# Contraction split of the rotated-query latent matmuls in `latent_q`, cross-attention pair phase

A Trainium2 kernel in raw Bass, reviewed for correctness before it was run.

## The reference

~~~python
import numpy as np
import jax
import jax.numpy as jnp
def _softmax(x, axis=-1):
    return jax.nn.softmax(x, axis=axis)
def _gelu(x):
    return jax.nn.gelu(x, approximate=True)
def _silu(x):
    return jax.nn.silu(x)
def _sigmoid(x):
    return jax.nn.sigmoid(x)
def _layernorm(x, axis=-1, eps=1e-05):
    m = jnp.mean(x, axis=axis, keepdims=True)
    v = jnp.var(x, axis=axis, keepdims=True)
    return (x - m) / jnp.sqrt(v + eps)
def _scatter_add(tgt, idx, src, axis=0):
    return tgt.at[idx].add(src)
def _segment_sum(src, seg, n):
    return jax.ops.segment_sum(src, seg, n)
kernel_name = 'mk_decoder_postln_d1_seqx_r8_951b7f'
def setup_inputs(seed: int=0):
    np.random.seed(seed)
    _w = jnp.asarray
    def _rec_inputs():
        import jax
        import jax.numpy as jnp
        _rk = jax.random.key(seed)
        x = -0.0002928 + 1 * jax.random.normal(jax.random.fold_in(_rk, 1), (32, 64, 256), jnp.float32)
        _lenS = 64 - jax.random.randint(jax.random.fold_in(_rk, 7), (32,), 0, max(1, 64 // 4) + 1, jnp.int32)
        _lenS2 = 64 - jax.random.randint(jax.random.fold_in(_rk, 8), (32,), 0, max(1, 64 // 4) + 1, jnp.int32)
        _ctx_512P = jax.random.normal(jax.random.fold_in(_rk, 11), (32, 16, 64), jnp.float32)
        _ctx_512c = jax.random.dirichlet(jax.random.fold_in(_rk, 511), 0.3 * jnp.ones((16,), jnp.float32), (32, 64))
        _ctx_512t = jnp.einsum('bsk,bkd->bsd', _ctx_512c, _ctx_512P)
        _ctx_512t = _ctx_512t * jax.lax.rsqrt(jnp.mean(jnp.square(_ctx_512t)) + 1e-12) * 0.953939
        ctx_512 = 0.000227908 + 0.99994 * (_ctx_512t + 0.3 * jax.random.normal(jax.random.fold_in(_rk, 611), (32, 64, 64), jnp.float32))
        return (x, ctx_512)
    x, ctx_512 = _rec_inputs()
    def _L0_attn_setup():
        import jax, jax.numpy as jnp
        import numpy as np
        B, N, D, BS = (2, 512, 256, 32)
        def rms_norm(x):
            eps = jnp.asarray(jnp.finfo(x.dtype).eps, x.dtype)
            return x * jax.lax.rsqrt(jnp.mean(x * x, axis=-1, keepdims=True) + eps)
        def la_kernel(q, k, v, bs):
            b, n, d = q.shape
            T = n // bs
            qc = q.reshape(b, T, bs, d).transpose(1, 0, 2, 3)
            kc = k.reshape(b, T, bs, d).transpose(1, 0, 2, 3)
            vc = v.reshape(b, T, bs, d).transpose(1, 0, 2, 3)
            mask = jnp.tril(jnp.ones((bs, bs), q.dtype))
            def step(kv, qkv):
                qt, kt, vt = qkv
                s = jnp.einsum('bid,bjd->bij', qt, kt) * mask
                ot = jnp.einsum('bij,bjd->bid', s, vt) + jnp.einsum('bid,bde->bie', qt, kv)
                kv = kv + jnp.einsum('bjd,bje->bde', kt, vt)
                return (kv, ot)
            kv0 = jnp.zeros((b, d, d), q.dtype)
            _, o = jax.lax.scan(step, kv0, (qc, kc, vc))
            return o.transpose(1, 0, 2, 3).reshape(b, n, d)
        key = jax.random.key(seed)
        ks = jax.random.split(key, 6)
        scale = 0.02
        x = jax.random.normal(ks[0], (B, N, D), jnp.float32)
        Wq = jax.random.normal(ks[1], (D, D), jnp.float32) * scale
        Wk = jax.random.normal(ks[2], (D, D), jnp.float32) * scale
        Wv = jax.random.normal(ks[3], (D, D), jnp.float32) * scale
        Wg = jax.random.normal(ks[4], (D, D), jnp.float32) * scale
        Wp = jax.random.normal(ks[5], (D, D), jnp.float32) * scale
        return {'x': x, 'Wq': Wq, 'Wk': Wk, 'Wv': Wv, 'Wg': Wg, 'Wp': Wp}
    _L0_attn_all = _L0_attn_setup()
    _L0_attn_in = {k: v for k, v in _L0_attn_all.items() if k in ('Wq', 'Wk', 'Wv', 'Wg', 'Wp')}
    del _L0_attn_all
    def _L0_xattn_setup():
        import jax, jax.numpy as jnp
        import numpy as np
        B, S, L = (2, 128, 128)
        DIM_Q, H, K, D_C, D_CQ, R = (256, 16, 128, 64, 192, 64)
        def _rope_tables(length, dim):
            inv = 1.0 / 10000.0 ** (jnp.arange(0, dim, 2, dtype=jnp.float32) / dim)
            f = jnp.arange(length, dtype=jnp.float32)[:, None] * inv[None, :]
            sin = jnp.repeat(jnp.sin(f), 2, axis=-1)
            cos = jnp.repeat(jnp.cos(f), 2, axis=-1)
            return (sin, cos)
        def _rotate_half(x):
            half = x.shape[-1] // 2
            return jnp.concatenate([-x[..., half:], x[..., :half]], axis=-1)
        def _apply_rope(x, sin, cos):
            return x * cos + _rotate_half(x) * sin
        key = jax.random.key(seed)
        ks = jax.random.split(key, 8)
        return {'hidden_q': jax.random.normal(ks[0], (B, S, DIM_Q), jnp.float32), 'kv_c': jax.random.normal(ks[1], (B, L, D_C), jnp.float32), 'Wq': jax.random.normal(ks[2], (H * K, DIM_Q), jnp.float32) / np.sqrt(DIM_Q).astype(np.float32), 'w_kc_q': jax.random.normal(ks[3], (H, K, D_CQ), jnp.float32) / np.sqrt(K).astype(np.float32), 'w_kc_kv': jax.random.normal(ks[4], (H, K, D_C), jnp.float32) / np.sqrt(K).astype(np.float32), 'W_qr': jax.random.normal(ks[5], (H, D_CQ, R), jnp.float32) / np.float32(np.sqrt(D_CQ) * np.sqrt(R)), 'W_kr': jax.random.normal(ks[6], (H, D_C, R), jnp.float32) / np.sqrt(D_C).astype(np.float32), 'Wo': jax.random.normal(ks[7], (DIM_Q, H * K), jnp.float32) / np.sqrt(H * K).astype(np.float32)}
    _L0_xattn_all = _L0_xattn_setup()
    _L0_xattn_in = {k: v for k, v in _L0_xattn_all.items() if k in ('Wq', 'w_kc_q', 'w_kc_kv', 'W_qr', 'W_kr', 'Wo')}
    del _L0_xattn_all
    def _L0_ffn_setup():
        import jax
        import jax.numpy as jnp
        import numpy as np
        NUM_EXPERTS = 32
        HIDDEN = 256
        INTER = 96
        TOP_K = 8
        TAU = 0.05
        BATCH, SEQ = (2, 128)
        key = jax.random.key(seed)
        k1, k2, k3, k4 = jax.random.split(key, 4)
        return {'hidden_states': jax.random.normal(k1, (BATCH, SEQ, HIDDEN), dtype=jnp.float32), 'gate_weight': jax.random.normal(k2, (NUM_EXPERTS, HIDDEN), dtype=jnp.float32) * 0.02, 'gate_up_proj': jax.random.normal(k3, (NUM_EXPERTS, 2 * INTER, HIDDEN), dtype=jnp.float32) * 0.02, 'down_proj': jax.random.normal(k4, (NUM_EXPERTS, HIDDEN, INTER), dtype=jnp.float32) * 0.02, 'layer_alpha': jnp.array(1.0, dtype=jnp.float32)}
    _L0_ffn_all = _L0_ffn_setup()
    _L0_ffn_in = {k: v for k, v in _L0_ffn_all.items() if k in ('gate_weight', 'gate_up_proj', 'down_proj', 'layer_alpha')}
    del _L0_ffn_all
    return {'x': x, 'ctx_512': ctx_512, 'L0_attn_Wq': _L0_attn_in['Wq'], 'L0_attn_Wk': _L0_attn_in['Wk'], 'L0_attn_Wv': _L0_attn_in['Wv'], 'L0_attn_Wg': _L0_attn_in['Wg'], 'L0_attn_Wp': _L0_attn_in['Wp'], 'L0_xattn_Wq': _L0_xattn_in['Wq'], 'L0_xattn_w_kc_q': _L0_xattn_in['w_kc_q'], 'L0_xattn_w_kc_kv': _L0_xattn_in['w_kc_kv'], 'L0_xattn_W_qr': _L0_xattn_in['W_qr'], 'L0_xattn_W_kr': _L0_xattn_in['W_kr'], 'L0_xattn_Wo': _L0_xattn_in['Wo'], 'L0_ffn_gate_weight': _L0_ffn_in['gate_weight'], 'L0_ffn_gate_up_proj': _L0_ffn_in['gate_up_proj'], 'L0_ffn_down_proj': _L0_ffn_in['down_proj'], 'L0_ffn_layer_alpha': _L0_ffn_in['layer_alpha']}
def reference(x, ctx_512, L0_attn_Wq, L0_attn_Wk, L0_attn_Wv, L0_attn_Wg, L0_attn_Wp, L0_xattn_Wq, L0_xattn_w_kc_q, L0_xattn_w_kc_kv, L0_xattn_W_qr, L0_xattn_W_kr, L0_xattn_Wo, L0_ffn_gate_weight, L0_ffn_gate_up_proj, L0_ffn_down_proj, L0_ffn_layer_alpha):
    import jax
    import jax.numpy as jnp
    def _L0_attn_ref(x, Wq, Wk, Wv, Wg, Wp):
        import jax, jax.numpy as jnp
        import numpy as np
        B, N, D, BS = (2, 512, 256, 32)
        def rms_norm(x):
            eps = jnp.asarray(jnp.finfo(x.dtype).eps, x.dtype)
            return x * jax.lax.rsqrt(jnp.mean(x * x, axis=-1, keepdims=True) + eps)
        def la_kernel(q, k, v, bs):
            b, n, d = q.shape
            T = n // bs
            qc = q.reshape(b, T, bs, d).transpose(1, 0, 2, 3)
            kc = k.reshape(b, T, bs, d).transpose(1, 0, 2, 3)
            vc = v.reshape(b, T, bs, d).transpose(1, 0, 2, 3)
            mask = jnp.tril(jnp.ones((bs, bs), q.dtype))
            def step(kv, qkv):
                qt, kt, vt = qkv
                s = jnp.einsum('bid,bjd->bij', qt, kt) * mask
                ot = jnp.einsum('bij,bjd->bid', s, vt) + jnp.einsum('bid,bde->bie', qt, kv)
                kv = kv + jnp.einsum('bjd,bje->bde', kt, vt)
                return (kv, ot)
            kv0 = jnp.zeros((b, d, d), q.dtype)
            _, o = jax.lax.scan(step, kv0, (qc, kc, vc))
            return o.transpose(1, 0, 2, 3).reshape(b, n, d)
        xn = rms_norm(x)
        q = jax.nn.silu(jnp.einsum('bnd,od->bno', xn, Wq))
        k = jax.nn.silu(jnp.einsum('bnd,od->bno', xn, Wk))
        v = jax.nn.silu(jnp.einsum('bnd,od->bno', xn, Wv))
        g = jax.nn.sigmoid(jnp.einsum('bnd,od->bno', xn, Wg))
        o = la_kernel(q, k, v, BS) * g
        return jnp.einsum('bnd,od->bno', o, Wp)
    def _L0_xattn_ref(hidden_q, kv_c, Wq, w_kc_q, w_kc_kv, W_qr, W_kr, Wo):
        import jax, jax.numpy as jnp
        import numpy as np
        B, S, L = (2, 128, 128)
        DIM_Q, H, K, D_C, D_CQ, R = (256, 16, 128, 64, 192, 64)
        def _rope_tables(length, dim):
            inv = 1.0 / 10000.0 ** (jnp.arange(0, dim, 2, dtype=jnp.float32) / dim)
            f = jnp.arange(length, dtype=jnp.float32)[:, None] * inv[None, :]
            sin = jnp.repeat(jnp.sin(f), 2, axis=-1)
            cos = jnp.repeat(jnp.cos(f), 2, axis=-1)
            return (sin, cos)
        def _rotate_half(x):
            half = x.shape[-1] // 2
            return jnp.concatenate([-x[..., half:], x[..., :half]], axis=-1)
        def _apply_rope(x, sin, cos):
            return x * cos + _rotate_half(x) * sin
        Bv, Sv, _ = hidden_q.shape
        _, Lv, _ = kv_c.shape
        q_hk = (hidden_q @ Wq.T).reshape(Bv, Sv, H, K)
        q_big = jnp.einsum('bshk,hkq->bshq', q_hk, w_kc_q)
        sin_q, cos_q = _rope_tables(Sv, D_CQ)
        q_big = _apply_rope(q_big, sin_q[None, :, None, :], cos_q[None, :, None, :])
        sin_k, cos_k = _rope_tables(Lv, D_C)
        kv_r = _apply_rope(kv_c, sin_k[None], cos_k[None])
        q_r = jnp.einsum('bshq,hqr->bhsr', q_big, W_qr)
        k_r = jnp.einsum('bld,hdr->bhlr', kv_r, W_kr)
        scores = jnp.einsum('bhsr,bhlr->bhsl', q_r, k_r)
        attn = jax.nn.softmax(scores, axis=-1)
        ctx_c = jnp.einsum('bhsl,bld->bhsd', attn, kv_r)
        ctx_lat = jnp.einsum('bhsd,hkd->bhsk', ctx_c, w_kc_kv)
        ctx = ctx_lat.transpose(0, 2, 1, 3).reshape(Bv, Sv, H * K)
        return ctx @ Wo.T
    def _L0_ffn_ref(hidden_states, gate_weight, gate_up_proj, down_proj, layer_alpha):
        import jax
        import jax.numpy as jnp
        import numpy as np
        NUM_EXPERTS = 32
        HIDDEN = 256
        INTER = 96
        TOP_K = 8
        TAU = 0.05
        BATCH, SEQ = (2, 128)
        B, S, H = hidden_states.shape
        x = hidden_states.reshape(-1, H)
        T = x.shape[0]
        logits = x @ gate_weight.T
        probs = jax.nn.softmax(logits.astype(jnp.float32), axis=-1).astype(logits.dtype)
        topv, topi = jax.lax.top_k(probs, TOP_K)
        topv = topv / jnp.clip(topv.sum(axis=-1, keepdims=True), 1e-12)
        scaled = topv * layer_alpha.astype(topv.dtype)
        active = scaled >= TAU
        empty = ~jnp.any(active, axis=-1)
        fallback = jnp.arange(TOP_K)[None, :] == jnp.argmax(scaled, axis=-1)[:, None]
        active = active | empty[:, None] & fallback
        routing_weights = topv * active.astype(topv.dtype)
        routing_weights = routing_weights / jnp.clip(routing_weights.sum(axis=-1, keepdims=True), 1e-12)
        combine = jnp.zeros((T, NUM_EXPERTS), dtype=x.dtype)
        combine = combine.at[jnp.arange(T)[:, None], topi].add(routing_weights)
        def expert_step(acc, xs):
            w_gu, w_d, c_e = xs
            gu = x @ w_gu.T
            g, u = jnp.split(gu, 2, axis=-1)
            h = jax.nn.silu(g) * u
            acc = acc + h @ w_d.T * c_e[:, None]
            return (acc, None)
        out, _ = jax.lax.scan(expert_step, jnp.zeros_like(x), (gate_up_proj, down_proj, combine.T))
        return out.reshape(B, S, H)
    x = _layernorm(x + _L0_attn_ref(x, L0_attn_Wq, L0_attn_Wk, L0_attn_Wv, L0_attn_Wg, L0_attn_Wp), axis=-1)
    x = _layernorm(x + _L0_xattn_ref(x, ctx_512, L0_xattn_Wq, L0_xattn_w_kc_q, L0_xattn_w_kc_kv, L0_xattn_W_qr, L0_xattn_W_kr, L0_xattn_Wo), axis=-1)
    x = _layernorm(x + _L0_ffn_ref(x, L0_ffn_gate_weight, L0_ffn_gate_up_proj, L0_ffn_down_proj, L0_ffn_layer_alpha), axis=-1)
    return x
_drawn_inputs = setup_inputs
def setup_inputs(seed=0):
    import zlib
    import numpy as np
    out = dict(_drawn_inputs(seed))
    spreads = {}
    factors = {'L0_attn_Wg': 4.041,
     'L0_ffn_gate_weight': 8.0,
     'L0_ffn_gate_up_proj': 8.0,
     'L0_ffn_down_proj': 8.0}
    for name, (base, spread) in spreads.items():
        noise = np.random.default_rng([zlib.crc32(name.encode()), seed]).standard_normal(out[name].shape)
        drawn = base * np.exp(spread * noise) if base else spread * noise
        out[name] = jnp.asarray(drawn.astype(out[name].dtype))
    for name, factor in factors.items():
        out[name] = (out[name] * factor).astype(out[name].dtype)
    return out
~~~

## The kernel before

This version passed the check below.

Parts that the change does not touch are left out, as marked.

~~~python
from contextlib import ExitStack
import numpy as np
import concourse.bass as bass
from concourse import mybir
F32 = mybir.dt.float32
F32R = mybir.dt.float32r
I32 = mybir.dt.int32
ALU = mybir.AluOpType
ACT = mybir.ActivationFunctionType
AX = mybir.AxisListType.X
P = 128
D = 256
KC = D // P
SEQ = 64
TOKENS = 32 * SEQ
TILES = 4
BT = TILES * P
BLOCKS = TOKENS // BT
SEQS = BT // SEQ
PAIRS = 8
DC = 64
DQ = 192
HALF = DQ // 2
EXPERTS = 32
INTER = 96
TOPK = 8
TAU = 0.05
GROUP = 4
ROWS = GROUP * INTER // P
SHARE = INTER // ROWS
GROUPS = EXPERTS // GROUP
GW = GROUP * INTER
LN_EPS = 1e-5
RMS_EPS = float(np.finfo(np.float32).eps)
RSQRT_SEED = 1597463007.0
def build(nc, a, out, c_dram):
    ctx = ExitStack()
    sb = lambda stack, name, shape, dt=F32: stack.enter_context(nc.sbuf_tensor(name, shape, dt))
    sem = lambda name: ctx.enter_context(nc.semaphore(name))
# ... lines 40 to 47 left out
    a_lo = sb(att, "a_lo", [P, KC, PAIRS, 3 * P], F32R)
    m_w = sb(att, "m_w", [P, PAIRS, 4 * DC])
    ropeq = sb(att, "ropeq", [P, 6, SEQ])
    ropek = sb(att, "ropek", [P, 2, DC])
    mask = sb(att, "mask", [P, P])
    wp = sb(att, "wp", [P, KC, D])
# ... lines 54 to 60 left out
    u_w = sb(att, "u_w", [P, PAIRS, D])
    roped = sb(att, "roped", [P, 2, 4, BT])
    kv = sb(att, "kv", [P, SEQS, DC])
    kt = sb(att, "kt", [P, SEQS, DC])
    bd = sb(att, "bd", [P, SEQS, P])
    bdT = sb(att, "bdT", [P, SEQS, P])
# ... lines 67 to 86 left out
    e = prod[:, 0:4, :].rearrange("p (k a) n -> p k (a n)", k=2)
    flat = roped[:, :, :, :].rearrange("p a b n -> p (a b n)")
    at = flat[:, 0:2048].rearrange("p (k r s) -> p k r s", k=2, s=P)
    ct = flat[:, 2048:3072].rearrange("p (r s) -> p r s", s=P)
# ... lines 91 to 97 left out
    raw_w = [w.rearrange("p (c n) -> p c n", n=D)
             for w in (prod[:, 2, :], prod[:, 3, :], roped[:, 1, 2, :], roped[:, 1, 3, :])]
    att.close()
    ffn = ExitStack()
# ... lines 102 to 121 left out
    GU = KC * 2 * GW
# ... lines 123 to 128 left out
    ps = ctx.enter_context(nc.psum_tensor("ps", [P, 8, 512], F32))
    bank = lambda i: ps[:, i, :]
    KV_BANKS = (3, 5)
    FIRST_KV_BANKS = (4, 5)
    LOGITS = ps[:, 5, 0:TILES * EXPERTS]
    m_bank = lambda g, h: 4 + (g + h) % 2
    q_bank = lambda p, h: (6 if p < PAIRS - 1 else 2, 7)[h]
    LAST_LOGITS = ps[:, 4, 0:TILES * EXPERTS]
    s_ident, s_tables = sem("ident_loaded"), sem("tables_loaded")
# ... lines 138 to 183 left out
    class Own:
# ... lines 185 to 190 left out
        def need(self, n=None):
            self.eng.wait_ge(self.s, self.n if n is None else n)
        def restart(self):
            self.need()
# ... lines 195 to 200 left out
    def rsqrt(dve, own, value, y, t, half=None):
        own.need()
        own.step(dve.tensor_scalar(y.bitcast(I32), value.bitcast(I32), -0.5, RSQRT_SEED, ALU.mult, ALU.add))
        for _ in range(3):
            own.need()
            if half is not None:
                own.step(dve.scalar_tensor_tensor(out=t, in0=y, scalar=half, in1=y, op0=ALU.mult, op1=ALU.mult))
            else:
                own.step(dve.tensor_tensor(t, y, y, ALU.mult))
                own.need()
# ... lines 211 to 213 left out
    STEPS = 2 * BLOCKS * ROWS
    NB = 2 * BLOCKS
    FIRST_ORDER = ((0, 0), (0, 1), (0, 2), (1, 0), (1, 1), (0, 3), (1, 2), (1, 3))
    LAST_ORDER = ((0, 0), (0, 1), (0, 2), (1, 0), (1, 1), (1, 2), (0, 3), (1, 3))
    def turn_of(nb, first, last=False):
        return FIRST_ORDER[nb] if first else LAST_ORDER[nb] if last else (nb // BLOCKS % 2, nb % BLOCKS)
    def place(k, first, last=False):
        return (*turn_of(k // ROWS, first, last), k % ROWS)
    cols = lambda n: slice(n * BT, (n + 1) * BT)
    def over_groups(eng, body):
        body(0, True, False)
# ... lines 225 to 227 left out
    C_BANKS = (6, 7, 5, 4)
    def turn_c(pe, n):
        if n == LAST:
            pe.wait_ge(s_c, BLOCKS)
        else:
            pe.wait_ge(s_kept, 32 * LAST + 1)
        for t in range(TILES):
            src = rt[:, 3, t, :] if n == LAST else c_all[:, TILES * n + t, :]
            mm = pe.transpose(ps[0:EXPERTS, C_BANKS[n], t * P:(t + 1) * P], src, ident[:])
        mm.then_inc(s_ctp, 1)
# ... lines 238 to 241 left out
    def y_hi_out(act, n):
        src = x2T[:] if n == LAST else x2T_all[:, :, cols(n)]
        if n == LAST:
            act.wait_ge(s_x2T, 4 * BLOCKS)
        else:
            act.wait_ge(s_q, 24 * BLOCKS)
            act.wait_ge(s_kept, 32 * LAST + 1)
        act.activation(y_hi[:, :, cols(n)], src, ACT.Copy).then_inc(s_yhi, 1)
    def y_lo_out(pool, n):
        src = x2T[:] if n == LAST else x2T_all[:, :, cols(n)]
        pool.wait_ge(s_yhi, n + 1)
        for m in range(KC):
            ins = pool.tensor_tensor(y_lo[:, m, cols(n)], src[:, m], y_hi[:, m, cols(n)].bitcast(F32), ALU.subtract)
        ins.then_inc(s_ylo, 1)
    def f_hi_out(act, w, part):
        s = slice(part * 768, (part + 1) * 768)
        act.activation(f_hi[:, w, s], f_raw[:, w, s], ACT.Copy).then_inc(s_fhi, 1)
    F_PARTS = 6
    f_hi_step = lambda w, first, last: (20 if first else 14) if w == 0 else 2 if last else 4
    f_lo_step = lambda w, last: 15 if w == 0 else 3 if last else 5
    def f_lo_part(eng, w, g, part):
        eng.wait_ge(s_fhi, g * 3 + part // 2 + 1)
        s = slice(part * 384, (part + 1) * 384)
        ins = eng.tensor_tensor(f_lo[:, w, s], f_raw[:, w, s], f_hi[:, w, s].bitcast(F32), ALU.subtract)
        if part == F_PARTS - 1:
# ... lines 267 to 276 left out
    FINAL_BANKS = (4, 4, 4, 0)
    POOL_STEPS = range(14, 22)
    TURN_OUT_STEPS, STATS_STEPS, SCALE_STEPS, APPLY_STEPS = (15, 18, 21), (15, 18, 22), (16, 19, 23), (17, 20)
# ... lines 280 to 282 left out
    def ffn_scalar(act, x2T_out):
        def body(it, first, last):
# ... lines 285 to 290 left out
            for k in range(STEPS):
# ... lines 292 to 313 left out
                if 0 <= part < 3 and not last:
                    if part == 0:
                        act.wait_ge(s_fload[0], it * 32 + 64)
                        act.wait_ge(s_d, base + (6 if first else 4) * ROWS)
                    f_hi_out(act, 0, part)
                if last and k in APPLY_STEPS:
# ... lines 320 to 324 left out
        def final_apply(n):
            y = final_sum(n)
            act.wait_ge(s_scale, n + 1)
            for t in range(2 if n == LAST else TILES):
                act.activation(res[:, n, t], y[:, t], ACT.Identity, bias=fscale[:, n, 1, t:t + 1],
                               scale=fscale[:, n, 0, t:t + 1]).then_inc(s_res, 1)
# ... lines 331 to 339 left out
    def ffn_sync(sp, keep_x2):
# ... lines 341 to 370 left out
        for n in range(BLOCKS):
            if n == LAST:
# ... lines 373 to 375 left out
                sp.dma_start(out[n, :, 0:2], res[:, n, 0:2]).then_inc(s_out, 16)
            else:
                sp.wait_ge(s_res, TILES * (n + 1))
                sp.dma_start(out[n], res[:, n]).then_inc(s_out, 16)
        sp.wait_ge(s_out, 16 * (BLOCKS + 1))
    def ffn_vector(dve, own, residual2, norm2, shift_logits, route):
        dve.sem_inc(s_acc, 1)
        def final_norm(n, part):
            y = final_sum(n)
            own.need()
            if part == 0:
                for t in range(TILES):
                    dve.wait_ge(s_ft, n + 1 + (n == LAST and t >= 2))
                    own.step(dve.bn_stats(fst[:, t, :], y[:, t]))
            else:
                for t in range(TILES):
                    own.step(dve.bn_aggr(fmv[:, t, :], fst[:, t, :]))
# ... lines 393 to 399 left out
        def body(it, first, last):
# ... lines 401 to 403 left out
            def accumulate(nb):
# ... lines 405 to 408 left out
                dve.wait_ge(s_acc, it * NB + nb + 1)
                halves = 2 if last and nb == NB - 1 else 1
                for i in range(halves):
                    s = slice(i * BT // halves, (i + 1) * BT // halves)
                    a = acc[:, :, n * BT + s.start:n * BT + s.stop]
                    dve.tensor_tensor(a, a, ps[:, 6:8, s], ALU.add).then_inc(s_acc, 1)
# ... lines 415 to 530 left out
    LAST = BLOCKS - 1
# ... lines 532 to 584 left out
    def _(pool):
        pool.memset(bd[:, :, :], 0.0).then_inc(s_zero, 1)
        pool.wait_ge(s_const, 3 * 16)
        pool.wait_ge(s_zero, 1)
        cosk = ropek[:, 0, :].unsqueeze(1).broadcast_to((P, SEQS, DC))
        def rope_kv(b):
            pool.wait_ge(s_kv, 32 * b + 32)
# ... lines 592 to 596 left out
        def diagonal(b):
            pool.wait_ge(s_kprod, 3 * b + 3)
            for h in range(2):
                r = slice(64 * h, 64 * h + 64)
                if h:
                    pool.wait_ge(s_bd, 2 * b + 1)
# ... lines 603 to 607 left out
        def pairs(b, later, following):
            if later:
                pool.wait_ge(s_uo, 4 * b)
            for p in range(PAIRS):
                for k in range(2):
                    pool.wait_ge(s_rp, 24 * b + 3 * p + k + 1)
                    if p >= 2 and k == 0:
                        pool.wait_ge(s_qr, 8 * b + p - 1)
                    pool.tensor_tensor(roped[:, p % 2, k], prod[:, 2 * k], prod[:, 2 * k + 1], ALU.add)\
                        .then_inc(s_rope, 1)
        def cross(b, following):
            if following:
                rope_kv(b + 1)
                pool.wait_ge(s_seqfree, b + 1)
                diagonal(b + 1)
            else:
                for n in range(LAST):
                    y_lo_out(pool, n)
                    for part in range(F_PARTS if n == 0 else 0):
                        f_lo_part(pool, 0, 0, part)
        over_blocks(linear, pairs, cross)
        ffn_pool(pool)
    @block.scalar
    def _(act):
# ... lines 632 to 647 left out
        def bdT_out(b, i):
            act.wait_ge(s_bdt, 2 * b + i + 1)
            f = KV_BANKS[i] if b else FIRST_KV_BANKS[i]
            act.activation(bdT[:, 4 * i:4 * i + 4, :].rearrange("p s n -> p (s n)"), bank(f), ACT.Copy)\
                .then_inc(s_bdT, 1)
# ... lines 653 to 656 left out
        def linear(b):
# ... lines 658 to 668 left out
            for g in range(PAIRS // 2):
                act.wait_ge(s_mps, g + 1)
                act.activation(m_w[0:64, 2 * g:2 * g + 2, :],
                               ps[0:64, m_bank(g, 0), :].rearrange("p (r n) -> p r n", r=2), ACT.Copy).then_inc(s_m, 1)
            for i in range(2, 8):
# ... lines 674 to 684 left out
        def pairs(b, later, following):
            act.wait_ge(s_x1, 4 * b + 4)
            if later:
                x2T_out(b - 1, 2, 5)
            else:
                act.activation(x1[:], xn[:], ACT.Copy).then_inc(s_x1c, 1)
            for p in range(PAIRS):
                act.wait_ge(s_qr, 8 * b + p + 1)
                if p < PAIRS - 1:
                    act.activation(lq[:, p].rearrange("p (h n) -> p h n", h=2), ps[:, 6:8, 0:256], ACT.Copy)\
                        .then_inc(s_lq, 1)
                else:
                    act.activation(lq[:, p, 0:256], ps[:, q_bank(p, 0), 0:256], ACT.Copy)
                    act.activation(lq[:, p, 256:512], ps[:, q_bank(p, 1), 0:256], ACT.Copy).then_inc(s_lq, 1)
                if later and p == 0:
                    x2T_out(b - 1, 3, 2)
# ... lines 701 to 707 left out
        def cross(b, following):
# ... lines 709 to 724 left out
            if following:
# ... lines 726 to 752 left out
                bdT_out(n, 1)
            else:
                for m in range(LAST):
                    cT_out(act, m)
# ... lines 757 to 778 left out
    def _(dve):
        own = Own(dve, s_own_v)
        bc = lambda x, n: x.unsqueeze(2).broadcast_to((P, x.shape[1], n))
        def norm_rows(src, t0, n, s_done):
# ... lines 783 to 790 left out
            if n == 1:
                own.step(dve.tensor_scalar(half, mv[:, t0:t0 + n, 1], LN_EPS, -0.5, ALU.add, ALU.mult))
            rsqrt(dve, own, val, y, w, half if n == 1 else None)
            own.need()
            for t in range(t0, t0 + n):
# ... lines 796 to 835 left out
        def linear(b):
# ... lines 837 to 848 left out
            for g in range(PAIRS // 2):
                dve.wait_ge(s_mps, g + 1)
                dve.tensor_scalar(m_w[64:P, 2 * g:2 * g + 2, :],
                                  ps[64:P, m_bank(g, 1), :].rearrange("p (r n) -> p r n", r=2), 1.0, None, ALU.mult)\
                    .then_inc(s_m2, 1)
# ... lines 854 to 881 left out
        def pairs(b, later, following):
            own.need()
            for p in range(PAIRS):
# ... lines 885 to 887 left out
                for k in range(3):
                    if k < 2:
# ... lines 890 to 893 left out
                        times(prod[:, 2 * k + 1], f + 1 - k, 2 * k + 1).then_inc(s_rp, 1)
                    else:
                        if p >= 2:
                            dve.wait_ge(s_qr, 8 * b + p - 1)
                        dve.wait_ge(s_q, 24 * b + 3 * p + 3)
                        times(roped[:, p % 2, 2], f + 2, 4)
                        times(roped[:, p % 2, 3], f + 2, 5).then_inc(s_rp, 1)
                if later and p == 0:
                    norm2(b - 1, 3)
# ... lines 903 to 957 left out
        def route(b, part):
# ... lines 959 to 994 left out
            elif part == 4:
# ... lines 996 to 1000 left out
                tt(r2, r2, r1, ALU.add)
            else:
                red(row(0), r2, ALU.add)
                own.need()
# ... lines 1005 to 1010 left out
        def cross(b, following):
            n = b + 1
            if following:
# ... lines 1014 to 1020 left out
                silu(n, 2)
                normalise(b, 1)
                silu(n, 3)
                shift(b, 2)
                silu(n, 4)
                residual2(b, 0, 4)
                normalise(b, 2)
                silu(n, 5)
                norm2(b, 0)
                shift(b, 3)
                residual2(b, 1, 4)
                normalise(b, 3, (0,))
                masked(n)
                normalise(b, 3, (1,))
                gated(n, 0)
                gated(n, 1)
                norm2(b, 1)
                residual1(n, 0)
                residual2(b, 2, 4)
                residual1(n, 1)
                norm1(n)
                xT_lo_out(n, 0, s_x1hi, s_x1lo)
                xT_lo_out(n, 1, s_x1hi, s_x1lo)
                residual2(b, 3, 4)
                norm2(b, 2)
            else:
                shift(b, 0)
                normalise(b, 0)
                shift(b, 1)
                normalise(b, 1)
                shift(b, 2)
                residual2(b, 0, 6)
                normalise(b, 2)
                shift(b, 3)
                residual2(b, 1, 6)
                normalise(b, 3)
                norm2(b, 0)
                residual2(b, 2, 6)
                norm2(b, 1)
        over_blocks(linear, pairs, cross)
        ffn_vector(dve, own, residual2, norm2, shift_logits, route)
    @block.tensor
    def _(pe):
        def turn_x(b, m, s_in, s_done):
            for t in range(TILES):
                pe.wait_ge(s_in, 4 * b + t + 1)
                mm = pe.transpose(ps[:, 6 + m, t * P:(t + 1) * P], xn[:, t, m * P:(m + 1) * P], ident[:])
            mm.then_inc(s_done, 1)
        def projection(b, i):
            w, m = (0, 1, 2, 3)[i // 2], i % 2
            if i == 0:
                pe.wait_ge(s_xtlo, 2 * b + 2)
            if i >= 2:
                pe.wait_ge(s_pa, 6 * b + i - 1)
            if w == 2:
                for t in (2 * m, 2 * m + 1):
                    s = slice(t * P, (t + 1) * P)
                    for kc in range(KC):
                        mm = split_matmuls(pe, ps[:, 6 + m, (t % 2) * D:(t % 2 + 1) * D], xT_hi[:, kc, s],
                                           xT_lo[:, kc, s], w_hi[:, w, kc, :], w_lo[:, w, kc, :],
                                           kc == 0, kc == KC - 1)
            else:
                s = slice(m * P, (m + 1) * P)
                for kc in range(KC):
                    mm = split_matmuls(pe, bank(6 + m), w_hi[:, w, kc, s], w_lo[:, w, kc, s], xT_hi[:, kc, :],
                                       xT_lo[:, kc, :], kc == 0, kc == KC - 1)
            mm.then_inc(s_pj, 1)
        def self_scores(b):
            pe.wait_ge(s_th, 8 * b + 7)
            for t in range(TILES):
                s = slice(t * P, (t + 1) * P)
                for kc in range(KC):
                    mm = pe.matmul(ps[:, 6, s], kT[:, kc, s], qT[:, kc, s], start=kc == 0, stop=kc == KC - 1)
            mm.then_inc(s_st, 1)
        def self_context(b, m):
            if m == 0:
                pe.wait_ge(s_th, 8 * b + 8)
                pe.wait_ge(s_pa, 6 * b + 6)
                pe.wait_ge(s_sm, b + 1)
            for t in range(TILES):
                s = slice(t * P, (t + 1) * P)
                mm = pe.matmul(ps[:, 7 - m, s], v[:, t, m * P:(m + 1) * P], st[:, s], start=True, stop=True)
            mm.then_inc(s_ot, 1)
        def attn_out(b, i):
            pe.wait_ge(s_og, 2 * b + 2)
            for t in (2 * i, 2 * i + 1):
                for kc in range(KC):
                    mm = pe.matmul(ps[:, 7 - i, (t % 2) * D:(t % 2 + 1) * D], gT[:, kc, t * P:(t + 1) * P],
                                   wp[:, kc, :], start=kc == 0, stop=kc == KC - 1)
            mm.then_inc(s_y, 1)
        def turn_kv(b, i, f):
            pe.wait_ge(s_bd, 2 * b + 2)
            for q in range(4 * i, 4 * i + 4):
                mm = pe.transpose(ps[:, f, (q % 4) * P:(q % 4 + 1) * P], bd[:, q, :], ident[:])
            mm.then_inc(s_bdt, 1)
        def fold_m():
            pe.wait_ge(s_raw2, 2 * 16)
            for g in range(PAIRS // 2):
                if g >= 2:
                    pe.wait_ge(s_m, g - 1)
                    pe.wait_ge(s_m2, g - 1)
                for p in (2 * g, 2 * g + 1):
                    for k in range(4):
                        for h in range(2):
                            r = slice(64 * h, 64 * h + 64)
                            o = (p % 2 * 4 + k) * DC
                            mm = pe.matmul(ps[r, m_bank(g, h), o:o + DC], l_qr[r, p, k, :], r_kr[r, p, :],
                                           start=True, stop=True)
                mm.then_inc(s_mps, 1)
        def fold_a(k0, k1):
            pe.wait_ge(s_raw1, 32)
            for k in range(k0, k1):
                p, kc = k // KC, k % KC
                if k >= 4:
                    pe.wait_ge(s_alo, k - 3)
                o = ps[:, k % 4, 0:384]
                l = [raw_wq[:, 2 * p + h, kc * P:(kc + 1) * P] for h in range(2)]
                for h in range(2):
                    mm = pe.matmul(o.rearrange("p (k n) -> p k n", k=3)[:, :, 64 * h:64 * h + 64], l[h],
                                   raw_kcq[:, 2 * p + h, :].rearrange("p (k n) -> p k n", k=3),
                                   start=True, stop=True)
                mm.then_inc(s_aps, 1)
        def fold_u():
            pe.wait_ge(s_raw3, 32)
            pe.wait_ge(s_m, PAIRS // 2)
            pe.wait_ge(s_m2, PAIRS // 2)
            for i in range(PAIRS // 2):
                if i >= 2:
                    pe.wait_ge(s_u, i - 1)
                for c in (2 * i, 2 * i + 1):
                    for h in range(2):
                        head = 4 * (c % 4) + 2 * h + c // 4
                        mm = pe.matmul(ps[64 * h:64 * h + 64, 4 + i % 2, (c % 2) * D:(c % 2 + 1) * D],
                                       raw_kv[:, head, :], raw_wo[:, head, :], start=True, stop=True)
                mm.then_inc(s_ups, 1)
        def turn_x2(b, t, f):
            pe.wait_ge(s_x2, 4 * b + t + 1)
            for m in range(KC):
                mm = pe.transpose(ps[:, f, m * P:(m + 1) * P], x1[:, t, m * P:(m + 1) * P], ident[:])
            mm.then_inc(s_x2t, 1)
        def logits(b, place):
            pe.wait_ge(s_x2T, 4 * b + 4)
            for t in range(TILES):
                for kc in range(KC):
                    mm = pe.matmul(place[:, t * EXPERTS:(t + 1) * EXPERTS], x2T[:, kc, t * P:(t + 1) * P],
                                   gate_w[:, kc, :], start=kc == 0, stop=kc == KC - 1)
            mm.then_inc(s_lg, 1)
        def keep_warm(n, f=0):
            for _ in range(n):
                pe.matmul(ps[:, f, 0:2 * P], ones[:, 0:P], ones[:], start=True, stop=True)
        def linear(b):
            pe.wait_ge(s_ones, 1)
            keep_warm(9)
            pe.wait_ge(s_ident, 16)
            turn_x(b, 0, s_xn, s_xt)
            turn_x(b, 1, s_xn, s_xt)
            keep_warm(3)
            pe.wait_ge(s_wlo, 1)
            projection(b, 0)
            projection(b, 1)
            fold_m()
            pe.wait_ge(s_wlo, 4)
            for i in range(2, 8):
                projection(b, i)
            fold_a(0, 4)
            self_scores(b)
            fold_a(4, 8)
            self_context(b, 0)
            self_context(b, 1)
            fold_a(8, 12)
            pe.wait_ge(s_const, 3 * 16)
            attn_out(b, 0)
            fold_a(12, 14)
            attn_out(b, 1)
            fold_a(14, 16)
            fold_u()
            pe.wait_ge(s_u, PAIRS // 2 - 1)
            turn_kv(b, 0, FIRST_KV_BANKS[0])
            pe.wait_ge(s_u, PAIRS // 2)
            turn_kv(b, 1, FIRST_KV_BANKS[1])
            turn_x(b, 0, s_x1, s_x1t)
            turn_x(b, 1, s_x1, s_x1t)
            pe.wait_ge(s_alo, PAIRS * KC)
            pe.wait_ge(s_tables, 4 * 16)
            pe.sem_inc(s_kept, 1)
        def pairs(b, later, following):
            def latent_q(p):
                if p == 0:
                    pe.wait_ge(s_bdT, 2 * b + 2)
                if p >= 1:
                    pe.wait_ge(s_lq, 8 * b + p)
                for k in range(4):
                    if k < 2:
                        pe.wait_ge(s_rope, 16 * b + 2 * p + k + 1)
                    elif k == 2:
                        pe.wait_ge(s_rp, 24 * b + 3 * p + 3)
                    for h in range(2):
                        for th in range(2):
                            i = slice(64 * h, 64 * h + 64)
                            r = 64 * (h ^ th)
                            mm = pe.matmul(ps[r:r + 64, q_bank(p, h), 0:256], m_w[i, p, k * DC:(k + 1) * DC],
                                           roped[i, p % 2, k, 256 * th:256 * th + 256], start=k == 0, stop=k == 3)
                mm.then_inc(s_qr, 1)
            pe.wait_ge(s_x1lo, 2 * b + 2)
            for p in range(PAIRS):
                if p == 1:
                    pe.wait_ge(s_bdT, 2 * b + 2)
                if later and p == 1:
                    turn_x2(b - 1, 2, 5)
                    pe.wait_ge(s_r2, 4 * b)
                    pe.wait_ge(s_ct, 8 * b)
                if p >= 2:
                    pe.wait_ge(s_rp, 24 * b + 3 * p - 3)
                if later and p == 2:
                    turn_x2(b - 1, 3, 2)
                if later and p == 3:
                    logits(b - 1, LOGITS)
                for k in range(3):
                    if later and k == 2 and p in (1, 2):
                        pe.wait_ge(s_x2T, 4 * b - 2 + p)
                    if later and k == 2 and p == 3:
                        pe.wait_ge(s_lsub, b)
                    s = slice(k * P, (k + 1) * P)
                    for kc in range(KC):
                        mm = split_matmuls(pe, bank(3 * (p % 2) + k), a_hi[:, kc, p, s], a_lo[:, kc, p, s],
                                           xT_hi[:, kc, :], xT_lo[:, kc, :], kc == 0, kc == KC - 1)
                    mm.then_inc(s_q, 1)
                if p >= 1:
                    latent_q(p - 1)
            latent_q(PAIRS - 1)
        def cross(b, following):
            n = b + 1
            def scores(t):
                pe.wait_ge(s_rp, 24 * b + 24)
                if t >= 1:
                    pe.wait_ge(s_sub, 8 * b + 2 * t)
                for p in range(PAIRS):
                    if t == 0:
                        pe.wait_ge(s_lq, 8 * b + p + 1)
                    for r in range(2):
                        i = slice(64 * r, 64 * r + 64)
                        for odd in range(2):
                            c = 256 * (r ^ t // 2) + t % 2 * P + 64 * odd
                            o = 64 * (p)
                            mm = pe.matmul(ps[64 * odd:64 * odd + 64, r, o:o + 64], lq[i, p, c:c + 64],
                                           bdT[i, 2 * t + odd, i], start=True, stop=True)
                        if p == PAIRS - 1:
                            mm.then_inc(s_sc, 1)
            def turn(t):
                for p in range(PAIRS):
                    if p % 4 == 0:
                        pe.wait_ge(s_nrm, 8 * b + 2 * t + p // 4 + 1)
                    mm = pe.transpose(ps[:, 2 + p // 4, (p % 4) * P:(p % 4 + 1) * P], e[:, t % 2, p * P:(p + 1) * P],
                                      ident[:])
                mm.then_inc(s_tp, 1)
            def context(t):
                pe.wait_ge(s_at, 4 * b + t + 1)
                if following and t >= 1:
                    pe.wait_ge(s_r2, 4 * b + t)
                if not following and t == 0:
                    pe.wait_ge(s_cT, LAST)
                for h in range(2):
                    if following and t == 3 and h == 1:
                        pe.wait_ge(s_x2T, 4 * b + 2)
                    if not following and t >= 1:
                        pe.wait_ge(s_ct, 8 * b + 2 * t)
                    pe.matmul(bank(4 + h), bd[:, 2 * t + h, :], at[:, t % 2, :, 64 * h:64 * h + 64],
                              start=True, stop=True).then_inc(s_av, 1)
            def project(t):
                f = 4 if following else 6
                pe.wait_ge(s_ct, 8 * b + 2 * t + 2)
                if not following and t >= 1:
                    pe.wait_ge(s_r2, 4 * b + t)
                for c in range(PAIRS):
                    mm = pe.matmul(ps[:, f, 0:D], ct[:, c, :], u_w[:, (c + 4 * (t // 2)) % 8, :],
                                   start=c == 0, stop=c == PAIRS - 1)
                mm.then_inc(s_uo, 1)
            def xout(t):
                pe.wait_ge(s_ct, 8 * b + 6)
                if t >= 1:
                    pe.wait_ge(s_x2T, 4 * b + t)
                turn_x2(b, t, 5)
            if following:
                pe.wait_ge(s_lq, 8 * b + 7)
                turn_x(n, 0, s_xn, s_xt)
                pe.wait_ge(s_lq, 8 * b + 8)
                turn_x(n, 1, s_xn, s_xt)
                scores(0)
                projection(n, 0)
                projection(n, 1)
                scores(1)
                turn(0)
                projection(n, 2)
                context(0)
                projection(n, 3)
                scores(2)
                projection(n, 4)
                turn(1)
                project(0)
                projection(n, 5)
                context(1)
                projection(n, 6)
                scores(3)
                projection(n, 7)
                turn(2)
                project(1)
                self_scores(n)
                context(2)
                self_context(n, 0)
                self_context(n, 1)
                xout(0)
                turn(3)
                attn_out(n, 0)
                project(2)
                attn_out(n, 1)
                xout(1)
                context(3)
                pe.drain().then_inc(s_seqfree, 1)
                project(3)
                turn_x(n, 0, s_x1, s_x1t)
                turn_x(n, 1, s_x1, s_x1t)
                pe.wait_ge(s_at, 4 * b + 4)
                turn_kv(n, 0, KV_BANKS[0])
                pe.wait_ge(s_ct, 8 * b + 8)
                turn_kv(n, 1, KV_BANKS[1])
            else:
                pe.wait_ge(s_lq, 8 * b + 7)
                turn_c(pe, 0)
                pe.wait_ge(s_lq, 8 * b + 8)
                turn_c(pe, 1)
                pe.wait_ge(s_rp, 24 * b + 24)
                turn_c(pe, 2)
                scores(0)
                keep_warm(6, 3)
                scores(1)
                turn(0)
                context(0)
                scores(2)
                keep_warm(3, 7)
                turn(1)
                project(0)
                context(1)
                scores(3)
                keep_warm(2, 7)
                turn(2)
                project(1)
                context(2)
                ffn_up(pe, 0, 0, True)
                turn(3)
                project(2)
                context(3)
                ffn_up(pe, 0, 1, True)
                project(3)
        over_blocks(linear, pairs, cross)
        ffn_tensor(pe, turn_x2, logits)
    ctx.close()
def _constants():
    f = np.float32
    c = {"ident": np.eye(P, dtype=f)}
    j, i = np.arange(P)[:, None], np.arange(P)[None, :]
    c["mask"] = ((j // SEQ == i // SEQ) & (j <= i)).astype(f)
    def table(dim):
        inv = (f(1.0) / np.power(f(10000.0), np.arange(0, dim, 2, dtype=f) / f(dim))).astype(f)
        ang = np.repeat(np.arange(SEQ, dtype=f)[:, None] * inv[None, :], 2, axis=1)
        return np.sin(ang).astype(f), np.cos(ang).astype(f)
    sin, cos = table(DQ)
    low, high = np.arange(0, 64), np.arange(64, 96)
    rows = np.stack([cos[:, low], -sin[:, low], cos[:, low + HALF], sin[:, low + HALF],
                     np.concatenate([cos[:, high], cos[:, high + HALF]], 1),
                     np.concatenate([sin[:, high + HALF], -sin[:, high]], 1)])
    c["ropeq"] = np.ascontiguousarray(np.tile(rows.transpose(2, 0, 1), (2, 1, 1))).astype(f)
    sin, cos = table(DC)
    sin = np.concatenate([-sin[:, :32], sin[:, 32:]], 1)
    c["ropek"] = np.ascontiguousarray(np.tile(np.stack([cos, sin], axis=1), (2, 1, 1))).astype(f)
    c["rev_index"] = np.tile(np.arange(EXPERTS, 0, -1, dtype=f)[None], (P, 1))
    return c
def kernel(**inputs):
    import concourse.bacc as bacc
    from concourse.bass_utils import run_bass_kernel_spmd as run
    x = {k: np.asarray(v) for k, v in inputs.items()}
    tiles = lambda w: w.reshape(-1, P, w.shape[-1]).transpose(1, 0, 2)
    order = np.r_[0:64, 96:160, 64:96, 160:192, 160:192, 64:96]
    lay = {
        "x": x["x"].reshape(BLOCKS, TILES, P, D).transpose(0, 2, 1, 3),
        "ctx_512": x["ctx_512"].reshape(BLOCKS, SEQS, SEQ, DC).transpose(0, 2, 1, 3),
        **{n: tiles(x[n].T) for n in ("L0_attn_Wq", "L0_attn_Wk", "L0_attn_Wv", "L0_attn_Wg", "L0_attn_Wp",
                                      "L0_ffn_gate_weight", "L0_xattn_Wo")},
        "L0_xattn_Wq": tiles(x["L0_xattn_Wq"]),
        "L0_xattn_w_kc_q": x["L0_xattn_w_kc_q"][:, :, order[0:DQ]].transpose(1, 0, 2),
        "L0_xattn_w_kc_kv": x["L0_xattn_w_kc_kv"].transpose(1, 0, 2),
        "L0_xattn_W_qr": x["L0_xattn_W_qr"][:, order].reshape(PAIRS, 2, 4 * 64, 64).transpose(1, 3, 0, 2)
                         .reshape(P, PAIRS * 4 * 64),
        "L0_xattn_W_kr": x["L0_xattn_W_kr"].reshape(PAIRS, 2, DC, 64).transpose(1, 3, 0, 2).reshape(P, PAIRS * DC),
        "L0_ffn_gate_up_proj": x["L0_ffn_gate_up_proj"].reshape(GROUPS, GROUP, 2, ROWS, SHARE, KC, P)
                               .transpose(0, 6, 5, 2, 3, 1, 4).reshape(GROUPS, P, KC * 2 * GW),
        "L0_ffn_down_proj": x["L0_ffn_down_proj"].transpose(0, 2, 1).reshape(GROUPS, GROUP, ROWS, SHARE, D)
                            .transpose(0, 1, 3, 2, 4).reshape(GROUPS, P, ROWS * D),
        "L0_ffn_layer_alpha": x["L0_ffn_layer_alpha"].reshape(1, 1),
        **_constants(),
    }
    nc = bacc.Bacc("TRN2", target_bir_lowering=False, num_devices=1)
    arrays = {n: np.ascontiguousarray(v) for n, v in lay.items()}
    aps = {n: nc.dram_tensor("in_" + n, v.shape, mybir.dt.from_np(v.dtype), kind="ExternalInput").ap()
           for n, v in arrays.items()}
    out = nc.dram_tensor("out", (BLOCKS, P, TILES, D), F32, kind="ExternalOutput").ap()
    c_dram = nc.dram_tensor("routing", (GROUPS, GROUP, TOKENS), F32).ap()
# ... lines 1427 to 1430 left out
~~~

## The change

The latent query of each head pair is summed in PSUM over four 64-row chunks of the rotated query. Chunks 2 and 3 each pack two 32-row pieces, the high parts of the two rotation halves. The change contracts these two chunks as two 32-row matmuls apiece, accumulating into the same output. Chunks 0 and 1 keep their 64-row form, and the sum, the output layout and the semaphore protocol stay as they were.

~~~diff
--- before.py
+++ after.py
@@ -1217,10 +1217,11 @@
                     for h in range(2):
                         for th in range(2):
                             i = slice(64 * h, 64 * h + 64)
                             r = 64 * (h ^ th)
-                            mm = pe.matmul(ps[r:r + 64, q_bank(p, h), 0:256], m_w[i, p, k * DC:(k + 1) * DC],
-                                           roped[i, p % 2, k, 256 * th:256 * th + 256], start=k == 0, stop=k == 3)
+                            for j in ((i,) if k < 2 else (slice(64 * h, 64 * h + 32), slice(64 * h + 32, 64 * h + 64))):
+                                mm = pe.matmul(ps[r:r + 64, q_bank(p, h), 0:256], m_w[j, p, k * DC:(k + 1) * DC],
+                                               roped[j, p % 2, k, 256 * th:256 * th + 256], start=k == 0, stop=k == 3)
                 mm.then_inc(s_qr, 1)
             pe.wait_ge(s_x1lo, 2 * b + 2)
             for p in range(PAIRS):
                 if p == 1:
~~~

## The check

The check is the build for the chip, then a run in the instruction-level simulator with its race detector on. The run must end, and the outputs must be finite and agree with the reference within bounds. The ways it can end:

A. it passes
B. a data race: two accesses to the same memory (SBUF, PSUM or DRAM) that nothing orders, a PSUM bank conflict among them
C. a semaphore race: a wait that different increments can meet, or an increment or clear that is not ordered with a wait and can change what the wait sees
D. deadlock or hang: instructions wait on each other for ever, whether the build finds the cycle, the simulator stops, or the run times out
E. NaN or inf turns up in an output or on the way
F. wrong values: finite, but they differ from the reference by more than the check allows
G. a read of memory that was never written or still holds another tile's data, or an access out of bounds
H. the build refuses the kernel: no space, an operand or instruction that the hardware rules do not allow, or a check of the builder such as low-precision accumulation
I. the chip stops the program with an error

## The review, before the run

**PSUM writes from different row tiles (riskiest).** Before the change, the row tile of a matmul is fixed by `h`, with operands on partitions 0-63 or 64-127. The bank is fixed by `h` as well: `q_bank = lambda p, h: (6 if p < PAIRS - 1 else 2, 7)[h]`. The two row tiles therefore never share a bank, although 2 × 256 fp32 columns would fit in one. `scores` follows the same pattern, with row tile `r` going to bank `r`.

After the change, at k = 2, h = 0, th = 0 the code issues two consecutive matmuls:
- `j = 0:32`, row group 0, writing `ps[0:64, 6, 0:256]`
- `j = 32:64`, row group 1, writing `ps[0:64, 6, 0:256]`

They use disjoint rows of the array, the same bank, the same quadrants 0 and 1, and the same 256 columns. No wait stands between them.

The Trainium skill's PSUM page says that different row tiles may not access one bank at the same time, that the hardware does not arbitrate, and that software must keep them apart. It reports an error at four or more fp32 columns when two row tiles write one bank × quadrant. Here there are 256 columns. The TensorE page says matmuls in different row groups run concurrently, starting about 4 ns apart, so the overlap is real.

Each `latent_q` call has 2 values of k × 2 of h × 2 of th = 8 such pairs. There are 8 calls per block and 4 blocks, so 256 pairs in all.

**Could the old code already do this?** In `fold_m`, the last matmul of g = 0 (h = 1) writes bank 5, partitions 64-127. The first matmul of g = 1 (h = 0) writes bank 5, partitions 0-63. The row tiles differ and the bank is the same, but the quadrants differ. The old `latent_q` never put two row tiles on one bank × quadrant. A passing predecessor therefore says nothing in favour of the new pairs.

**Accumulation flags.** `start=k == 0` is true only for unsplit chunks, so no second start clears a partial sum. At k = 3 both halves carry `stop=True`, so the second half adds after a stop. The stop flag has no effect on the chip and the written bits remain set, so there the sum is complete.

**Operands.** `m_w[j, ...]` and `roped[j, ...]` use the same slice, and the two slices cover 64h to 64h+64 exactly once. Row starts are 0, 32, 64 and 96, all legal row-tile positions for 32 rows. Output starts stay at 0 or 64 with 64 columns of the array. There is a small risk that the builder dislikes a 32-row by 64-column tile at 96.

**Semaphores.** `mm.then_inc(s_qr, 1)` still sits on the last matmul issued, giving one increment per call. Matmuls complete in program order, so `s_qr` at `8 * b + p + 1` still means that all 24 matmuls (16 before) are done. No wait moved, and no deadlock appears.

**Input readiness.** At k = 2, `pe.wait_ge(s_rp, 24 * b + 3 * p + 3)` covers both `times(roped[:, p % 2, 2]...)` and `times(roped[:, p % 2, 3]...)`. Before DVE or Pool reuses slot `p % 2`, it waits for `s_qr` at `8 * b + p - 1`, so `latent_q(p - 2)` has finished. `m_w` is covered by the `s_m` and `s_m2` waits in `fold_u`.

**Bank readers.** ACT reads banks 6 and 7 (2 and 7 for the last pair) after `s_qr`. The next `latent_q` waits for `s_lq`. Both are unchanged.

**Numerics.** The fp32 sum is only regrouped. Executed one after another on the chip, the values would agree with the reference.

**Least trusted place.** The inner `for j` loop sends two row groups into one bank and quadrant. If the detector treats all TensorE writes as ordered by the queue, it does not report this pair. The hazard is documented, and the old layout pays for an extra bank apparently to avoid it.

Chances: A 27%, B 60%, C 1%, D 1%, E 1%, F 2%, G 1%, H 6%, I 1%.

Forecast: B

## The result

The version failed with a data race.

~~~text
PsumBankConflict: PSUM bank conflict (core 0): PE WRITE(ps) and the earlier PE WRITE(ps) both use PSUM bank 6, partitions 0-31, and nothing orders them: the earlier instruction is PE instruction #277 and engine PE is only synchronized with PE instructions through #250. PSUM collision: two Tensor Engine matmuls from different row tiles (stationary operands at SBUF partitions 0 and 32, tiling mode 32x64) write the same PSUM bank quadrant (partitions 0-63 and 0-63) without ordering. The PE array runs different row tiles of one tiling mode concurrently; on trn2 this is NRT error 1004 (PSUM_COLLISION) at 4 or more fp32 columns per matmul and silently wrong sums at 1-2 columns. Order the two with a semaphore wait, or put them on different banks. (neuron-cc's scheduler fences such pairs, in a pass concourse does not run; Tile serializes the accesses to each PSUM bank.)
Prior Instruction I-4756 :  PE Matmult wait:S[rope_products_ready]>=3 out=[dt.float32@ps_set+3072:[[4096, 64], [1, 256]]] in=[dt.float32@roped_set+1024:[[4096, 32], [1, 256]], dt.float32@m_w_set+128:[[2048, 32], [1, 64]]] start_tensor_calc=False stop_tensor_calc=False tile_size=(32, 64) tile_position=(0, 0) 
Current Instruction I-4757 :  PE Matmult out=[dt.float32@ps_set+3072:[[4096, 64], [1, 256]]] in=[dt.float32@roped_set+132096:[[4096, 32], [1, 256]], dt.float32@m_w_set+65664:[[2048, 32], [1, 64]]] start_tensor_calc=False stop_tensor_calc=False tile_size=(32, 64) tile_position=(32, 0) 
~~~

## Why

**The fault.** The change splits chunks 2 and 3 of `latent_q` by contraction rows:

`for j in ((i,) if k < 2 else (slice(64 * h, 64 * h + 32), slice(64 * h + 32, 64 * h + 64))):`

Both halves keep the same destination, `ps[r:r + 64, q_bank(p, h), 0:256]`. The start partition of the operands selects the row tile. The two halves are therefore different row tiles writing the same bank, quadrants and columns, with no wait between them.

**Placing the message.**
- `ps_set+3072` is 6 × 512, so bank 6 from partition 0, which is what h = 0, th = 0 gives (`r = 64 * (h ^ th)` = 0).
- A row of `roped` has 2 × 4 × 512 = 4096 elements. Offset 1024 is partition 0, slot 0, k = 2, th = 0. Offset 132096 is 32 × 4096 + 1024, the same column at partition 32.
- A row of `m_w` has 8 × 256 = 2048 elements. Offset 128 is partition 0, p = 0, k = 2. Offset 65664 is 32 × 2048 + 128, the same at partition 32.
- The prior instruction's wait is `>=3`, which equals `24 * b + 3 * p + 3` at b = 0, p = 0.

The pair is thus the first split of the first head pair of the first block: rows 0:32, then rows 32:64. The current instruction carries no wait. The prior one is PE instruction #277, and PE is synchronized with its own instructions only through #250. Issue order on PE does not count as order here, because the array runs different row tiles of one tiling mode concurrently.

**Why the old code passed.** With 64-row operands the row tile is `h`, and `q_bank` sends the two values of `h` to different banks. Matmuls accumulating into one region all came from one row tile.

**How far it reaches.** For each (h, th), four split matmuls write one region: two halves at k = 2 and two at k = 3. No wait stands between k = 2 and k = 3 either. A half at k = 2 is therefore also unordered against the opposite half at k = 3. That makes four unordered pairs per (h, th), or 16 per call.

**Repair.** No repaired version is shown. The smallest one is to take the split out and contract `i` in one matmul, with `m_w[i, ...]` and `roped[i, ...]`. This gives back the earlier text, which passed the check. It is a cure: one row tile per bank × quadrant remains, and the sum is the same apart from grouping.

If the split must stay, two other ways follow from the tool's advice, both not run:
- A semaphore wait at every change of row tile within a region, including from k = 2 to k = 3, with `stop=True` at k = 3 on the second half only.
- A separate bank for the second halves of each `h`, started at k = 2, plus an add on evacuation. One bank for both values of `h` would not do: h = 0, th = 0 and h = 1, th = 1 both write partitions 0-63, from row tiles 32 and 96. Using columns 256 to 511 of the same bank would not do, since the conflict is over the bank quadrant.

`start=k == 0, stop=k == 3`, the `s_qr` increment and the set of rows that the operand slices cover have nothing to do with the fault; the slices matter through the row tile that their start partition selects.

**Not settled.** The run stopped at the first pair, so it does not show whether a later fault exists. It also does not show how the detector treats a 64-row matmul at k = 1 against a 32-row half that starts at another partition.

## On a chip

Yes: the Trainium skill's "PSUM — Partial Sum Buffer" page reports, as measured, that two TensorE writes from different row tiles of one tiling mode into one bank and quadrant raise PSUM_COLLISION (status 1004) at four or more fp32 columns. These matmuls write 256 columns, and the tool message says the same. This kernel was not run on a chip.

## The review in hindsight

The review was right. It gave the exact pair that the tool named: "`j = 0:32`, row group 0, writing `ps[0:64, 6, 0:256]`" and "`j = 32:64`, row group 1, writing `ps[0:64, 6, 0:256]`", at k = 2, h = 0, th = 0.

The deciding step was to ask what fixes the row tile and what fixes the bank. Within a call both were fixed by `h` alone before the change; afterwards the bank still was, but the row tile at k = 2 and k = 3 depended on `j` as well. It also met the natural objection that the old code might already do this, by showing for `fold_m` that the neighbours fall in different quadrants. It did not let in-order completion of matmuls stand in for ordering between row tiles.

One thing is left incomplete by the count "2 values of k × 2 of h × 2 of th = 8 such pairs". It is right for adjacent halves, which is what it counts. The halves at k = 2 also meet the opposite halves at k = 3 in the same region without a wait, which makes 16 pairs per call. The forecast does not change, but a repair has to cover all of them.

## What to carry to other kernels

When a change slices the contraction dimension of a matmul, work out the row tile from the operands' start partition and list every bank and quadrant that each row tile writes. Count the pairs across all accumulation steps into the region, not only neighbouring instructions. A layout that gives each row group its own bank, though the data would fit in one, may be there for exactly this reason.
